# A change to a kernel

A Trainium2 kernel in raw Bass. Each change is traced through the code before it is run; then its result is given, and at the end why.

## The inputs

From the reference program:

~~~python
kernel_name = 'mk_gnn_ffn_d1_gnn_r8_b69f6c'
~~~

The reference program's inputs, by name, type and shape:

~~~text
x: float32 [6250, 256]
src: int32 [106250]
dst: int32 [106250]
edge_attr3_1x1: float32 [106250, 1, 1]
L0_gnn_W: float32 [256, 256]
L0_gnn_w_att_src: float32 [1, 4, 64]
L0_gnn_w_att_dst: float32 [1, 4, 64]
L0_ffn_Wr: float32 [256, 8]
L0_ffn_br: float32 [8]
L0_ffn_W1: float32 [8, 256, 256]
L0_ffn_b1: float32 [8, 256]
L0_ffn_g1: float32 [8, 256]
L0_ffn_be1: float32 [8, 256]
L0_ffn_m1: float32 [8, 256]
L0_ffn_v1: float32 [8, 256]
L0_ffn_W2: float32 [8, 256, 256]
L0_ffn_b2: float32 [8, 256]
L0_ffn_g2: float32 [8, 256]
L0_ffn_be2: float32 [8, 256]
L0_ffn_m2: float32 [8, 256]
L0_ffn_v2: float32 [8, 256]
L0_ffn_Wo: float32 [8, 256, 256]
L0_ffn_bo: float32 [8, 256]
~~~

## The kernel

This version passes the check below. Parts that the changes do not touch are left out, as marked.

~~~python
from contextlib import ExitStack
import concourse.bass as bass
from concourse import mybir
ALU = mybir.AluOpType
ACT = mybir.ActivationFunctionType
AX = mybir.AxisListType
# ... lines 7 to 13 stand in the diff
KC = D // P
H = 4
DH = D // H
ROW = D + H
ROWX = ROW + H
TE = 18
WIN = P * TE
TH = TE * H
EX = 8
SLOPE = 0.2
LN_EPS = 1e-5
BN_EPS = 1e-3
# ... lines 26 to 34 stand in the diff
        self.k, self.off = k, off
    @property
    def n(self):
        return self.off if isinstance(self.k, int) else self.k * 2 + self.off
    @property
    def half(self):
        return self.off // 2 if isinstance(self.k, int) else self.k + self.off // 2
    @property
    def par(self):
        return self.off % 2
    def begins(self, d):
# ... lines 46 to 53 stand in the diff
            first += 1
    turns = (hi - first) // 2
    if turns > 0:
# ... lines 57 to 64 stand in the diff
    def start(self, base):
        self.base, self.count = base, 0
    def did(self, ins):
        ins.then_inc(self.sem, 1)
        self.count += 1
    def settle(self, alone=None):
        self.eng.wait_ge(self.sem, self.base + self.count)
        if alone is not None:
            self.eng.sem_inc(alone, 1)
def gnn_ffn_kernel(nc, x, src, dst, dist, W, att_src, att_dst, Wr, br, W1, b1, g1, be1, m1, v1, W2, b2, g2, be2,
                   m2, v2, Wo, bo, out):
    N = x.shape[0]
    E = src.shape[0]
    TILES = N // NT
    NP = TILES // 2
    EB = E // NT
    assert NP * 2 * NT == N and EB * NT == E and TILES + 1 <= P and NP >= 4
    EPAD = (-(E + WIN)) % P
    PADDED = E + WIN + EPAD
    with ExitStack() as ctx:
        def sb(name, shape, dt=F32):
            return ctx.enter_context(nc.sbuf_tensor(name, shape, dt))
        def bank(name):
            return ctx.enter_context(nc.psum_tensor(name, [P, 512], F32))
        def sem(name):
            return ctx.enter_context(nc.semaphore(name))
        table = nc.dram_tensor("table", [N, ROW], F32, kind="Internal").ap()
        src_pad = nc.dram_tensor("src_pad", [PADDED], I32, kind="Internal").ap()
        dst_pad = nc.dram_tensor("dst_pad", [PADDED + P], I32, kind="Internal").ap()
        dist_pad = nc.dram_tensor("dist_pad", [PADDED], F32, kind="Internal").ap()
        ident = sb("ident", [P, P])
        iota_i = sb("iota_i", [P, NT], I32)
        iota = sb("iota", [P, NT])
# ... lines 98 to 100 left out
        node = sb("node", [P, TILES])
# ... lines 102 to 106 left out
        pad_fill = sb("pad_fill", [P, TE], I32)
        neg_fill = sb("neg_fill", [P, TE], I32)
        w1 = sb("w1", [P, EX * KC, D])
        w2 = sb("w2", [P, EX * KC, D])
        wo = sb("wo", [P, EX * KC, D])
# ... lines 112 to 118 stand in the diff
        wx = sb("wx", [P, KC, ROWX])
# ... lines 120 to 127 stand in the diff
        x_res = sb("x_res", [P, RING, 2, D])
        rel = sb("rel", [P, 2, TE, H])
        esrc = sb("esrc", [P, 2, TH])
        turned = sb("turned", [TH, 2, 2, P])
        change = sb("change", [TH, 2, P + 1])
# ... lines 133 to 151 stand in the diff
        rstd = sb("rstd", [P, 2])
        xn = sb("xn", [P, 2, D])
        x1 = sb("x1", [P, RING, 2, D])
        xT = sb("xT", [P, RING, KC, 2, NT])
        rsub = sb("rsub", [P, 2, EX])
# ... lines 157 to 162 left out
        h1 = sb("h1", [P, KC, 2, NT])
        h2 = sb("h2", [P, KC, 2, NT])
        bankA, bankB, bankC = bank("bankA"), bank("bankB"), bank("bankC")
        bankE = [bank("bankE0"), bank("bankE1")]
        bankH1, bankH2, bankY = bank("bankH1"), bank("bankH2"), bank("bankY")
        attn_in, small_in, pads_src = sem("attn_in"), sem("small_in"), sem("pads_src")
        weights_in = sem("weights_in")
        consts = sem("consts")
        dve_step = sem("dve_step")
        act_step = sem("act_step")
        fills = sem("fills")
        wx_ready, bn_turned, bn_sum, bn_root, bn_ready = (
            sem("wx_ready"), sem("bn_turned"), sem("bn_sum"), sem("bn_root"), sem("bn_ready"))
        t_x = [sem("t_x0"), sem("t_x1")]
        t_var, t_std, t_norm, t_turned, t_xT, t_ft, t_rows = (
            sem("t_var"), sem("t_std"), sem("t_norm"), sem("t_turned"), sem("t_xT"), sem("t_ft"), sem("t_rows"))
        t_stored = [sem("t_stored0"), sem("t_stored1")]
        p_in, p_first, p_coarse, p_block, p_fetched, p_row, p_flag, p_ready = (
            sem("p_in"), sem("p_first"), sem("p_coarse"), sem("p_block"), sem("p_fetched"), sem("p_row"),
            sem("p_flag"), sem("p_ready"))
# ... lines 183 to 194 stand in the diff
            sem("logit_ready"), sem("ex_ready"), sem("msg_ready"), sem("agg_done"))
        var_ready, std_ready, xn_ready, xT_done, xT_ready = (
            sem("var_ready"), sem("std_ready"), sem("xn_ready"), sem("xT_done"), sem("xT_ready"))
        route_done, rsub_ready, rexp_ready, gate_ready, gateT_done, gateT_kept = (
            sem("route_done"), sem("rsub_ready"), sem("rexp_ready"), sem("gate_ready"), sem("gateT_done"),
            sem("gateT_kept"))
        h1_done, h1_kept, h2_done, h2_kept, y_done, y_added = (
            sem("h1_done"), sem("h1_kept"), sem("h2_done"), sem("h2_kept"), sem("y_done"), sem("y_added"))
        out_stored = [sem("out_stored0"), sem("out_stored1")]
        table2 = nc.dram_tensor("table2", [N, ROW], F32, kind="Internal").ap()
        CH = -(-E // P)
        gp_rows = gath[:, 0, 0, 0, :]
# ... lines 207 to 211 left out
        gp_onehot = gath[:, 0, 1, 4, 0:NT]
        gp_onehot_t = gath[:, 0, 1, 5, 0:P]
        gp_nmax, gp_cmax, gp_zmax = (gath[:, 0, 1, 6, i * H:(i + 1) * H] for i in range(3))
        gp_edm = gath[:, 0, 1, 7, 0:2 * H]
# ... lines 216 to 222 left out
        max_in, max_rows, sum_in, sum_rows = sem("max_in"), sem("max_rows"), sem("sum_in"), sem("sum_rows")
        max_spread = sem("max_spread")
        max_free, sum_free, tile_go, res_free = sem("max_free"), sem("sum_free"), sem("tile_go"), sem("res_free")
        sum_masks, sum_edge, sum_logit, sum_ex, sum_msg, sum_agg = (
            sem("sum_masks"), sem("sum_edge"), sem("sum_logit"), sem("sum_ex"),
            sem("sum_msg"), sem("sum_agg"))
        res_ready, res_stored, gp_tables, gp_plan = sem("res_ready"), sem("res_stored"), sem("gp_tables"), sem("gp_plan")
        MAX_STEPS, SUM_STEPS, TILE_STEPS = 3, 5, 5
        def general(eng, path):
            eng.wait_ge(p_ready, 1)
            flag = eng.value_load(plan_i[0:1, P:P + 1], min_val=0, max_val=2 * P)
            with eng.If(flag > 0):
                path()
        xin = x_res
        xnt = x1
# ... lines 238 to 243 stand in the diff
        scr2 = spare[:, 2 * EB:3 * EB]
        att = spare[:, 3 * EB:3 * EB + 2 * D].rearrange("p (k c) -> p k c", k=2)
        att_prod = spare[:, 3 * EB + 2 * D:3 * EB + 3 * D]
        J = TILES + 1
        blk_i = sb("blk_i", [P, 1], I32)
# ... lines 249 to 259 left out
        def _(sp):
# ... lines 261 to 286 left out
            def path():
                sp.sem_inc(res_free, 1)
                with sp.Fori(0, TILES) as j:
                    sp.wait_ge(res_ready, j + 1)
                    sp.dma_start(table2[bass.ds(j * NT, NT), :], gp_res[0:NT, :]).then_inc(res_stored, 16)
                    sp.wait_ge(res_stored, j * 16 + 16)
                    sp.sem_inc(res_free, 1)
                sp.wait_ge(sum_free, TILES * CH + 1)
                sp.dma_start(table.rearrange("(a b) c -> a (b c)", a=NT), table2.rearrange("(a b) c -> a (b c)", a=NT)).then_inc(gp_tables, 16)
                sp.dma_start(src_pad[0:N].rearrange("(p j) -> p j", p=NT), ids_i[0:NT, :]).then_inc(gp_tables, 16)
                sp.dma_start(dst_pad[1:1 + N].rearrange("(p j) -> p j", p=NT), ids_i[0:NT, :]).then_inc(gp_tables, 16)
                sp.dma_start(dst_pad[1 + N:1 + N + WIN].rearrange("(a b) -> a b", a=P), neg_fill[:, 0:TE]).then_inc(gp_tables, 16)
                sp.dma_start(dist_pad[0:N].rearrange("(p j) -> p j", p=NT), ones[0:NT, 0:TILES]).then_inc(gp_tables, 16)
                sp.wait_ge(gp_tables, 16 * 5)
                sp.wait_ge(gp_plan, 1)
            general(sp, path)
            sp.nop().then_inc(setup_done, 1)
            def load_windows(g):
                for u in range(2):
                    first = sp.value_load(plan_i[0:1, bass.ds(g.n * 2 + u, 1)], min_val=0, max_val=E)
# ... lines 307 to 336 stand in the diff
            sp.wait_ge(out_stored[1], 16 * (NP // 2))
        @block.gpsimd
        def _(pool):
            pool.memset(ident[:], 1.0).then_inc(consts, 1)
            pool.memset(pad_fill[:], 0).then_inc(fills, 1)
# ... lines 342 to 347 left out
            pool.iota(iota_i[:], [[1, NT]], base=0, channel_multiplier=0).then_inc(consts, 1)
            pool.iota(base_i[:], [[NT, TILES]], base=0, channel_multiplier=0).then_inc(consts, 1)
# ... lines 350 to 355 left out
            def path():
# ... lines 357 to 395 left out
        def _(pe):
# ... lines 397 to 401 left out
            def turn_x(g):
# ... lines 403 to 405 left out
                for u in range(2):
                    for c in range(KC):
                        mm = pe.transpose(bankA[:, (u * KC + c) * NT:(u * KC + c + 1) * NT],
                                          xnt[0:NT, g.par, u, c * P:(c + 1) * P], ident[0:NT, 0:NT])
                mm.then_inc(t_turned, 1)
            def project(g):
# ... lines 412 to 414 left out
                for u in range(2):
                    for c in range(KC):
                        mm = pe.matmul(bankE[u][0:NT, 0:ROWX], xT[:, g.par, c, u, :], wx[:, c, :],
# ... lines 418 to 431 left out
            def turn_logits(g):
                pe.wait_ge(rel_ready, g.n + 1)
                pe.wait_ge(esrc_kept, g.n + 1)
                for u in range(2):
                    pe.transpose(bankA[0:TH, u * 2 * P:u * 2 * P + P], esrc[:, u, :], ident[:, :])
                    mm = pe.transpose(bankA[0:TH, u * 2 * P + P:(u + 1) * 2 * P],
                                      rel[:, u, :, :].rearrange("p t h -> p (t h)"), ident[:, :])
                mm.then_inc(turn_done, 1)
            def turn_back(g):
                pe.wait_ge(seg_done, g.n + 1)
                for u in range(2):
                    pe.transpose(bankB[:, (u * 2) * TH:(u * 2 + 1) * TH], scan_end[:, u, :], ident[0:TH, 0:TH])
                    mm = pe.transpose(bankB[:, (u * 2 + 1) * TH:(u * 2 + 2) * TH], change[:, u, 1:P + 1],
                                      ident[0:TH, 0:TH])
                mm.then_inc(back_done, 1)
            def to_nodes(g):
                pe.wait_ge(onehot_ready, g.n + 1)
# ... lines 449 to 472 stand in the diff
                pe.wait_ge(xn_ready, g.n * 2 + 2)
                for u in range(2):
                    for c in range(KC):
                        mm = pe.transpose(bankA[:, (c * 2 + u) * NT:(c * 2 + u + 1) * NT],
                                          xn[0:NT, u, c * P:(c + 1) * P], ident[0:NT, 0:NT])
                mm.then_inc(xT_done, 1)
            def route(g):
                pe.wait_ge(xT_ready, g.n + 1)
                for u in range(2):
                    o = bankC[0:NT, ROUTE + u * EX:ROUTE + (u + 1) * EX]
                    for c in range(KC):
                        pe.matmul(o, xT[:, g.par, c, u, :], wr[:, c, :], start=(c == 0), stop=False)
                    mm = pe.matmul(o, ones[0:1, 0:NT], br_row[0:1, :], start=False, stop=True)
                mm.then_inc(route_done, 1)
            def turn_gate(f):
                pe.wait_ge(gate_ready, f.n + 1)
                for u in range(2):
                    mm = pe.transpose(bankC[0:EX, u * NT:(u + 1) * NT], gate[0:NT, u, :], ident[0:NT, 0:NT])
                mm.then_inc(gateT_done, 1)
            def out_bias(f):
                pe.wait_ge(gateT_kept, f.n + 1)
                if not f.begins(1):
                    pe.wait_ge(y_added, f.n * YS)
# ... lines 496 to 543 stand in the diff
                    pe.sem_inc(passed, 1)
                    with pe.Fori(0, CH) as i:
                        pe.wait_ge(max_rows, i * 16 + 16)
                        for h in range(H):
                            mm = pe.matmul(bankA[0:NT, h * P:(h + 1) * P], gp_rows[:, D + h:D + h + 1].broadcast_to([P, NT]),
                                           ident[:, :], start=True, stop=True)
                        mm.then_inc(max_spread, 1)
                    with pe.Fori(0, CH) as i:
                        pe.wait_ge(sum_masks, j * CH + i + 1)
                        pe.matmul(bankB[:, 0:2 * H], gp_onehot_t[0:NT, :], gp_edm[0:NT, :], start=True, stop=True).then_inc(sum_edge, 1)
                        pe.wait_ge(sum_msg, j * CH + i + 1)
                        pe.matmul(bankE[0][0:NT, 0:ROW], gp_onehot[:, :], gp_rows[:, :], start=True, stop=True).then_inc(sum_agg, 1)
            general(pe, path)
            pe.wait_ge(weights_in, 16 * 3)
            body(None, Pair(0, 0))
            over_pairs(pe, 0, NP - 1, lambda f: body(f, f + 1), peel=1)
            body(Pair(0, NP - 1), None)
        @block.scalar
        def _(act):
            act.dma_start(wr[:], Wr.rearrange("(c k) e -> k c e", k=P)).then_inc(small_in, 16)
            act.dma_start(br_row[:], br.rearrange("(a e) -> a e", a=1)).then_inc(small_in, 16)
            act.dma_start(bo_rows[:], bo).then_inc(small_in, 16)
            for l, params in enumerate(((b1, g1, be1, m1, v1), (b2, g2, be2, m2, v2))):
                for i, prm in enumerate(params):
                    act.dma_start(bn_rows[16 * i:16 * i + 16, l, :], prm.rearrange("e (c k) -> (e c) k", k=P)).then_inc(small_in, 16)
# ... lines 569 to 605 left out
            def keep_esrc(g):
                act.wait_ge(rows_in[g.par], (g.half + 1) * PER_ROWS)
                act.activation(esrc[:].rearrange("p u (t h) -> p (u t) h", h=H),
                               gath[:, g.par, :, :, D:ROW].rearrange("p u t h -> p (u t) h"), ACT.Copy).then_inc(esrc_kept, 1)
# ... lines 610 to 619 stand in the diff
            def root1(g, u):
                act.wait_ge(var_ready, g.n * 2 + u + 1)
                act.activation(std[0:NT, u:u + 1], mv[0:NT, u, 1:2], ACT.Sqrt, bias=eps_ln[0:NT, :]).then_inc(std_ready, 1)
            def keep_x1T(g):
                act.wait_ge(xT_done, g.n + 1)
                act.activation(xT[:, g.par, :, :, :].rearrange("p c u n -> p (c u n)"), bankA[:, 0:2 * KC * NT], ACT.Copy).then_inc(xT_ready, 1)
            def exp_route(f):
                act.wait_ge(rsub_ready, f.n + 1)
                act.activation(rexp[0:NT, :, :], rsub[0:NT, :, :], ACT.Exp).then_inc(rexp_ready, 1)
            def keep_gate(f):
                act.wait_ge(gateT_done, f.n + 1)
                act.activation(gate_t[:].rearrange("e u n -> e (u n)"), bankC[0:EX, 0:2 * NT], ACT.Copy).then_inc(gateT_kept, 1)
            def relu(f, e, l, done, target, source):
                act.wait_ge(done, f.n * EX + e + 1)
                kept = h1_kept if l == 0 else h2_kept
                for hc in range(KC):
                    ins = act.activation(target[:, hc, :, :].rearrange("p u n -> p (u n)"),
# ... lines 637 to 639 left out
                ins.then_inc(kept, 1)
            def relu1(f, e):
                if e or not f.begins(1):
                    act.wait_ge(h2_done, f.n * EX + e)
                relu(f, e, 0, h1_done, h1, bankH1)
            def relu2(f, e):
                if e or not f.begins(1):
# ... lines 647 to 668 stand in the diff
                        act.wait_ge(sum_logit, j * CH + i + 1)
                        act.activation(gp_rows[:, D:ROW], gp_l, ACT.Exp).then_inc(sum_ex, 1)
            general(act, path)
            act.wait_ge(bn_ready, 1)
# ... lines 673 to 676 left out
        def _(dve):
# ... lines 678 to 685 left out
            for c in range(KC):
                for k in range(2):
                    own.did(dve.tensor_tensor(att_prod, wx[:, c, 0:D], att[:, k, :], ALU.mult))
                    own.settle()
                    ins = dve.tensor_reduce(wx[:, c, D + k * H:D + (k + 1) * H],
# ... lines 691 to 699 left out
            def norm(g):
                own.start(fixed + g.n * 2)
                dve.wait_ge(t_x[g.par], (g.half + 1) * 16)
                for u in range(2):
                    ins = dve.bn_stats(stats[0:NT, u, :], xin[0:NT, g.par, u, :])
                own.did(ins)
                own.settle(alone=passed)
                for u in range(2):
                    ins = dve.bn_aggr(mv[0:NT, u, :], stats[0:NT, u, :])
# ... lines 709 to 841 left out
            def shift_dst(g):
                dve.wait_ge(win_in[g.par], (g.half + 1) * PER_WIN)
                for u in range(2):
                    ins = dve.tensor_scalar(rel[:, u, :, :], dst_win[:, g.par, u, :].unsqueeze(2).broadcast_to([P, TE, H]),
                                            base[:, bass.ds(g.n * 2 + u, 1)], None,
                                            ALU.subtract)
                ins.then_inc(rel_ready, 1)
            def segments(g):
                dve.wait_ge(turn_kept, g.n + 1)
                own.did(dve.tensor_tensor(change[:, :, 1:P], turned[:, :, 1, 1:P], turned[:, :, 1, 0:P - 1], ALU.not_equal))
                own.settle()
                own.did(dve.tensor_scalar(reset[:], change[:, :, 0:P], -BIG, None, ALU.mult))
                own.settle()
                for u in range(2):
                    ins = dve.tensor_tensor_scan(scan[:, u, :], reset[:, u, :], turned[:, u, 0, :], -BIG, ALU.add, ALU.max)
# ... lines 857 to 888 stand in the diff
                pair_dst = edst[0:NT, bass.ds(g.n * 2, 2), :]
                own.did(dve.tensor_tensor(zmax[0:NT], pair_dst, nmax[0:NT], ALU.add))
                dve.tensor_copy(edm[0:NT, :, 0:H], pair_dst)
# ... lines 892 to 900 stand in the diff
                own.did(dve.tensor_tensor(z[:], esrc[:].rearrange("p u (t h) -> p (u t) h", h=H),
                                          cols[:, :, 0, :], ALU.add))
                own.settle()
                own.did(dve.scalar_tensor_tensor(lz[:], z[:], SLOPE, z[:], ALU.mult, ALU.max))
# ... lines 905 to 913 left out
            def messages(g, u):
                rows = gath[:, g.par, u, :, 0:D].rearrange("p t (h c) -> p t h c", h=H)
                dve.tensor_tensor(rows, rows, wgt[:, u * TE:(u + 1) * TE, :].unsqueeze(3).broadcast_to([P, TE, H, DH]),
                                  ALU.mult).then_inc(msg_ready, 1)
            def residual(g, u):
                dve.wait_ge(agg_done, g.n * 2 + u + 1)
                own.did(dve.tensor_scalar(rden[0:NT, u, :], bankE[u][0:NT, D:ROW], TINY, None, ALU.max))
# ... lines 921 to 933 stand in the diff
                dve.bn_aggr(mv[0:NT, u, :], stats[0:NT, u, :]).then_inc(var_ready, 1)
            def norm1(g, u):
                dve.wait_ge(std_ready, g.n * 2 + u + 1)
                own.did(dve.reciprocal(rstd[0:NT, u:u + 1], std[0:NT, u:u + 1]))
                own.settle()
                dve.tensor_scalar(xn[0:NT, u, :], x1[0:NT, g.par, u, :], mv[0:NT, u, 0:1], rstd[0:NT, u:u + 1],
                                  ALU.subtract, ALU.mult).then_inc(xn_ready, 1)
# ... lines 941 to 954 left out
            def add_y(f, k):
# ... lines 956 to 959 left out
                if k == 0:
                    dve.wait_ge(gate_ready, f.n + 1)
                    dve.tensor_tensor(acc.rearrange("n u c -> n (u c)"), bankY[0:NT, :], acc.rearrange("n u c -> n (u c)"),
                                      ALU.add).then_inc(y_added, 1)
                    return
                for u in range(2):
                    ins = dve.scalar_tensor_tensor(acc[:, u, :], bankY[0:NT, u * D:(u + 1) * D], gate[0:NT, u, k - 1:k],
                                                   acc[:, u, :], ALU.mult, ALU.add)
                ins.then_inc(y_added, 1)
            before = own.base + own.count
            def body(f, g, first=0):
                own.start(before if f is None else before + GNN_STEPS + f.n * (GNN_STEPS + FFN_STEPS))
                def a(stage, *more):
                    if g is not None:
                        stage(g, *more)
                def b(stage, *more):
# ... lines 976 to 988 stand in the diff
                b(add_y, 3)
                a(weigh)
                a(messages, 0)
                b(add_y, 4)
                a(messages, 1)
# ... lines 994 to 1007 stand in the diff
       "L0_ffn_g2", "L0_ffn_be2", "L0_ffn_m2", "L0_ffn_v2", "L0_ffn_Wo", "L0_ffn_bo"]
def kernel(**inputs):
    import numpy as np
    import concourse.bacc as bacc
# ... lines 1012 to 1021 left out
~~~

## The check

Each version is built for the chip and then run in the instruction-level simulator with its race detector on. The run must end, and the outputs must be finite and agree with the reference within bounds. A version can fail by a data race, a semaphore race, a deadlock, NaN or inf, wrong values, a read of memory that it has not written, or a refusal by the build. The simulator fills memory that was never written with NaN and refuses most reads of bytes that still belong to an earlier tile.

## Change 1, to the kernel above

~~~diff
--- before.py
+++ after.py
@@ -7,7 +7,7 @@
 F32 = mybir.dt.float32
 I32 = mybir.dt.int32
 U32 = mybir.dt.uint32
-F32R = mybir.dt.float32r
+BF16 = mybir.dt.bfloat16
 P = 128
 NT = 125
 D = 256
@@ -26,9 +26,12 @@
 BIG = 1e37
 TINY = 1e-30
 RING = 2
-ROUTE = 2 * TE * 3 * H
+PARTS = 3
+NCOL = PARTS * H + 1
+ROUTE = 2 * TE * NCOL
 YS = EX + 1
-GNN_STEPS = 26
+SMALL_RUN = 6
+GNN_STEPS = 32
 FFN_STEPS = 3
 class Pair:
     def __init__(self, k, off):
@@ -46,8 +49,8 @@
         return isinstance(self.k, int) and self.off < d
     def __add__(self, d):
         return Pair(self.k, self.off + d)
-def over_pairs(eng, lo, hi, body, peel=0):
-    first = lo
+def over_pairs(eng, lo, hi, body, peel=0, tail=0):
+    first, hi = lo, hi - tail
     for n in range(peel):
         if first < hi:
             body(Pair(0, first))
@@ -57,8 +60,8 @@
         with eng.Fori(0, turns) as k:
             body(Pair(k, first))
             body(Pair(k, first + 1))
-    if (hi - first) % 2:
-        body(Pair(0, hi - 1))
+    for n in range(hi - (hi - first) % 2, hi + tail):
+        body(Pair(0, n))
 class Chain:
     def __init__(self, eng, sem):
         self.eng, self.sem, self.base, self.count = eng, sem, 0, 0
@@ -112,7 +115,6 @@
         wr = sb("wr", [P, KC, EX])
         br_row = sb("br_row", [1, EX])
         bo_rows = sb("bo_rows", [EX, D])
-        bn_rows = sb("bn_rows", [5 * EX * KC, 2, P])
         bn_cols = sb("bn_cols", [P, 2, 5, EX * KC])
         bn_scale = sb("bn_scale", [P, 2, EX * KC])
         bn_shift = sb("bn_shift", [P, 2, EX * KC])
@@ -120,8 +122,10 @@
         edst = sb("edst", [P, TILES, H])
         plan_i = sb("plan_i", [1, P + 1], I32)
         gath = sb("gath", [P, RING, 2, TE, ROW])
-        onehot = sb("onehot", [P, 2, TE, NT], F32R)
-        onehot_t = sb("onehot_t", [P, 2, WIN], F32R)
+        onehot = sb("onehot", [P, 2, TE, NT])
+        onehot_b = sb("onehot_b", [P, 2, TE, NT], BF16)
+        onehot_t = sb("onehot_t", [P, 2, WIN], BF16)
+        dst_row = sb("dst_row", [P, WIN], I32)
         src_win = sb("src_win", [P, RING, 2, TE], U32)
         dst_win = sb("dst_win", [P, RING, 2, TE], I32)
         dist_win = sb("dist_win", [P, RING, 2, TE])
@@ -133,19 +137,19 @@
         reset = sb("reset", [TH, 2, P])
         scan = sb("scan", [TH, 2, P])
         scan_end = sb("scan_end", [TH, 2, P])
-        ends = sb("ends", [P, 2, 3, TH], F32R)
-        nmask = sb("nmask", [P, 2, TH])
+        ends = sb("ends", [P, 2, TE, NCOL], BF16)
+        ends_rest = sb("ends_rest", [P, 2, TE, H])
+        nmask = sb("nmask", [P, 2 * TE, 1])
         nval = sb("nval", [P, 2, TH])
         nmax = sb("nmax", [P, 2, H])
         zmax = sb("zmax", [P, 2, H])
         edm = sb("edm", [P, 2, 2 * H])
-        edm_hi = sb("edm_hi", [P, 2, 2 * H], F32R)
-        edm_lo = sb("edm_lo", [P, 2, 2 * H], F32R)
+        edm_rest = sb("edm_rest", [P, 2, 2 * H])
+        edm_parts = sb("edm_parts", [P, PARTS, 2, 2 * H], BF16)
         z = sb("z", [P, 2 * TE, H])
         lz = sb("lz", [P, 2 * TE, H])
         wgt = sb("wgt", [P, 2 * TE, H])
         rden = sb("rden", [P, 2, H])
-        aggn = sb("aggn", [P, 2, D])
         stats = sb("stats", [P, 2, 6])
         mv = sb("mv", [P, 2, 2])
         std = sb("std", [P, 2])
@@ -183,12 +187,12 @@
         setup_done = sem("setup_done")
         passed = sem("passed")
         win_in = [sem("win_in0"), sem("win_in1")]
-        dstT_in = sem("dstT_in")
+        dst_row_in = sem("dst_row_in")
         rows_in = [sem("rows_in0"), sem("rows_in1")]
         esrc_kept = sem("esrc_kept")
-        ends_ready = sem("ends_ready")
-        rel_ready, turn_done, turn_kept, seg_done, back_done, back_kept = (
-            sem("rel_ready"), sem("turn_done"), sem("turn_kept"), sem("seg_done"), sem("back_done"), sem("back_kept"))
+        ends_ready, onehot_kept = sem("ends_ready"), sem("onehot_kept")
+        rel_ready, turn_done, turn_kept, seg_done, back_done = (
+            sem("rel_ready"), sem("turn_done"), sem("turn_kept"), sem("seg_done"), sem("back_done"))
         onehot_ready, onehotT_ready, nodes_done, edm_ready, edge_done = (
             sem("onehot_ready"), sem("onehotT_ready"), sem("nodes_done"), sem("edm_ready"), sem("edge_done"))
         logit_ready, ex_ready, msg_ready, agg_done = (
@@ -238,6 +242,7 @@
         ft_rows = gath[:, 0, 0, 0:4, :].rearrange("p (r u) c -> p r u c", r=2)
         dst_all = gath[:, 1, 0, :, :].rearrange("p t c -> p (t c)")[:, 0:EB].bitcast(I32)
         dst_prev = gath[:, 1, 1, :, :].rearrange("p t c -> p (t c)")[:, 0:EB].bitcast(I32)
+        bn_rows = gath[:, 1, 0, :, :].rearrange("p t c -> p (t c)")[:, EB:EB + 2 * P].rearrange("p (l c) -> p l c", l=2)
         spare = gath[:, 0, 1, :, :].rearrange("p t c -> p (t c)")
         blk = spare[:, 0:EB].bitcast(I32)
         scr = spare[:, EB:2 * EB]
@@ -307,30 +312,32 @@
                     for buf, dram, off in ((src_win, src_pad.bitcast(U32), 0), (dst_win, dst_pad, 1), (dist_win, dist_pad, 0)):
                         sp.dma_start(buf[:, g.par, u, :], dram[bass.ds(first + off, WIN)].rearrange("(p t) -> p t", t=TE)).then_inc(win_in[g.par], 16)
                 sp.dma_start(x_res[0:NT, g.par, :, :], x_pairs[g.n]).then_inc(win_in[g.par], 16)
-            def load_dstT(g):
-                for u in range(2):
-                    first = sp.value_load(plan_i[0:1, bass.ds(g.n * 2 + u, 1)], min_val=0, max_val=E)
-                    sp.dma_start(onehot_t[:, u, :].bitcast(I32),
-                                 dst_pad[bass.ds(first + 1, WIN)].rearrange("(a t) -> a t", a=1).broadcast_to([P, WIN])).then_inc(dstT_in, 16)
+            def load_dst_row(g, u):
+                if not g.begins(1) or u:
+                    sp.wait_ge(onehotT_ready, g.n * 2 + u)
+                    sp.sem_inc(passed, 1)
+                first = sp.value_load(plan_i[0:1, bass.ds(g.n * 2 + u, 1)], min_val=0, max_val=E)
+                sp.dma_start(dst_row[:], dst_pad[bass.ds(first + 1, WIN)].rearrange("(a t) -> a t", a=1).broadcast_to([P, WIN])
+                             ).then_inc(dst_row_in, 16)
             def store(f):
                 sp.wait_ge(y_added, f.n * YS + YS)
                 sp.sem_inc(passed, 1)
                 sp.dma_start(out_pairs[f.n], x1[0:NT, f.par, :, :]).then_inc(out_stored[f.par], 16)
             load_windows(Pair(0, 0))
-            load_dstT(Pair(0, 0))
+            load_dst_row(Pair(0, 0), 0)
             load_windows(Pair(0, 1))
-            sp.wait_ge(edge_done, 1)
-            load_dstT(Pair(0, 1))
+            load_dst_row(Pair(0, 0), 1)
+            load_dst_row(Pair(0, 1), 0)
             def turn(f):
                 sp.wait_ge(agg_done, f.n * 2 + 2)
                 sp.wait_ge(xn_ready, f.n * 2 + 2)
                 sp.sem_inc(passed, 1)
                 load_windows(f + 2)
-                sp.wait_ge(edge_done, f.n + 2)
-                sp.sem_inc(passed, 1)
-                load_dstT(f + 2)
+                load_dst_row(f + 1, 1)
+                load_dst_row(f + 2, 0)
                 store(f)
             over_pairs(sp, 0, NP - 2, turn)
+            load_dst_row(Pair(0, NP - 1), 1)
             store(Pair(0, NP - 2))
             store(Pair(0, NP - 1))
             sp.wait_ge(out_stored[0], 16 * ((NP + 1) // 2))
@@ -449,24 +456,29 @@
                 pe.wait_ge(ends_ready, g.n + 1)
                 for u in range(2):
                     for t in range(TE):
-                        col = (u * TE + t) * 3 * H
-                        mm = pe.matmul(bankC[0:NT, col:col + 3 * H], onehot[:, u, t, :],
-                                       ends[:, u, :, t * H:(t + 1) * H], start=True, stop=True)
-                mm.then_inc(nodes_done, 1)
+                        col = (u * TE + t) * NCOL
+                        mm = pe.matmul(bankC[0:NT, col:col + NCOL], onehot_b[:, u, t, :], ends[:, u, t, :],
+                                       start=True, stop=True)
+                        if u * TE + t == 2 * TE - 1:
+                            mm.then_inc(nodes_done, 1)
+                        yield
             def to_edges(g):
-                pe.wait_ge(onehotT_ready, g.n + 1)
+                pe.wait_ge(onehotT_ready, g.n * 2 + 2)
                 pe.wait_ge(edm_ready, g.n + 1)
                 for u in range(2):
                     for t in range(TE):
                         col = (u * TE + t) * 2 * H
-                        for part in (edm_hi, edm_lo):
-                            mm = pe.matmul(bankB[:, col:col + 2 * H], onehot_t[0:NT, u, t:WIN:TE], part[0:NT, u, :],
-                                           start=(part is edm_hi), stop=(part is edm_lo))
-                mm.then_inc(edge_done, 1)
+                        for part in range(PARTS):
+                            mm = pe.matmul(bankB[:, col:col + 2 * H], onehot_t[0:NT, u, t:WIN:TE], edm_parts[0:NT, part, u, :],
+                                           start=(part == 0), stop=(part == PARTS - 1))
+                        if u * TE + t == 2 * TE - 1:
+                            mm.then_inc(edge_done, 1)
+                        yield
             def aggregate(g, u):
+                pe.wait_ge(onehot_kept, g.n * 2 + u + 1)
                 pe.wait_ge(msg_ready, g.n * 2 + u + 1)
                 for t in range(TE):
-                    mm = pe.matmul(bankE[u][0:NT, 0:ROW], onehot[:, u, t, :].bitcast(F32), gath[:, g.par, u, t, :],
+                    mm = pe.matmul(bankE[u][0:NT, 0:ROW], onehot[:, u, t, :], gath[:, g.par, u, t, :],
                                    start=(t == 0), stop=(t == TE - 1))
                 mm.then_inc(agg_done, 1)
             def turn_x1(g):
@@ -496,48 +508,68 @@
                 for u in range(2):
                     mm = pe.matmul(bankY[0:NT, u * D:(u + 1) * D], gate_t[:, u, :], bo_rows[:, :], start=True, stop=True)
                 mm.then_inc(y_done, 1)
-            def layer(weights, e, operand, target):
+            def layer(weights, e, operand, target, between):
                 for hc in range(KC):
                     for c in range(KC):
                         mm = pe.matmul(target[:, hc * 2 * NT:(hc + 1) * 2 * NT],
                                        weights[:, e * KC + c, hc * P:(hc + 1) * P], operand(c),
                                        start=(c == 0), stop=(c == KC - 1))
+                        if hc * KC + c < KC * KC - 1:
+                            between()
                 return mm
-            def layer1(f, e):
+            def layer1(f, e, between):
                 if e or not f.begins(1):
                     pe.wait_ge(h1_kept, f.n * EX + e)
-                layer(w1, e, lambda c: xT[:, f.par, c, :, :].rearrange("p u n -> p (u n)"), bankH1).then_inc(h1_done, 1)
-            def layer2(f, e):
+                layer(w1, e, lambda c: xT[:, f.par, c, :, :].rearrange("p u n -> p (u n)"), bankH1, between).then_inc(h1_done, 1)
+            def layer2(f, e, between):
                 pe.wait_ge(h1_kept, f.n * EX + e + 1)
                 if e or not f.begins(1):
                     pe.wait_ge(h2_kept, f.n * EX + e)
-                layer(w2, e, lambda c: h1[:, c, :, :].rearrange("p u n -> p (u n)"), bankH2).then_inc(h2_done, 1)
-            def layer3(f, e):
+                layer(w2, e, lambda c: h1[:, c, :, :].rearrange("p u n -> p (u n)"), bankH2, between).then_inc(h2_done, 1)
+            def layer3(f, e, between):
                 pe.wait_ge(h2_kept, f.n * EX + e + 1)
                 pe.wait_ge(y_added, f.n * YS + e + 1)
                 for u in range(2):
                     for c in range(KC):
                         mm = pe.matmul(bankY[0:NT, u * D:(u + 1) * D], h2[:, c, u, :], wo[:, e * KC + c, :],
                                        start=(c == 0), stop=(c == KC - 1))
+                        if u * KC + c < 2 * KC - 1:
+                            between()
                 mm.then_inc(y_done, 1)
+            def nothing():
+                pass
             def body(f, g):
-                attention = {0: lambda: turn_logits(g), 1: lambda: turn_back(g), 2: lambda: to_nodes(g),
-                             3: lambda: to_edges(g), 5: lambda: aggregate(g, 0), 6: lambda: aggregate(g, 1),
-                             8: lambda: turn_x1(g), 9: lambda: route(g)}
                 for s in range(EX + 2):
+                    if g is not None and s == 0:
+                        turn_logits(g)
+                    if g is not None and s == 1:
+                        turn_back(g)
+                    if f is not None and s == 2:
+                        out_bias(f)
+                    small = to_nodes(g) if g is not None and s == 2 else to_edges(g) if g is not None and s == 3 else iter(())
+                    def between():
+                        for _ in range(SMALL_RUN):
+                            next(small, None)
                     if f is not None:
                         if s < EX:
-                            layer1(f, s)
-                        if s == 0:
+                            layer1(f, s, nothing)
+                        if s == 1:
                             turn_gate(f)
-                        if s == 1:
-                            out_bias(f)
                         if 1 <= s <= EX:
-                            layer2(f, s - 1)
+                            layer2(f, s - 1, between)
                         if s >= 2:
-                            layer3(f, s - 2)
-                    if g is not None and s in attention:
-                        attention[s]()
+                            layer3(f, s - 2, between)
+                    for _ in small:
+                        pass
+                    if g is not None:
+                        if s == 5:
+                            aggregate(g, 0)
+                        if s == 6:
+                            aggregate(g, 1)
+                        if s == 8:
+                            turn_x1(g)
+                        if s == 9:
+                            route(g)
             def path():
                 with pe.Fori(0, TILES) as j:
                     pe.wait_ge(tile_go, j + 1)
@@ -610,10 +642,11 @@
             def keep_turned(g):
                 act.wait_ge(turn_done, g.n + 1)
                 act.activation(turned[:].rearrange("r u k e -> r (u k e)"), bankA[0:TH, 0:4 * P], ACT.Copy).then_inc(turn_kept, 1)
-            def keep_back(g):
-                act.wait_ge(back_done, g.n + 1)
-                act.activation(ends[:, :, 0:2, :].rearrange("p u k c -> p u (k c)"),
-                               bankB[:, 0:4 * TH].rearrange("p (u c) -> p u c", u=2), ACT.Copy).then_inc(back_kept, 1)
+            def keep_onehot(g, u):
+                act.wait_ge(onehot_ready, g.n + 1)
+                if not g.begins(1):
+                    act.wait_ge(agg_done, g.n * 2)
+                act.activation(onehot[:, u, :, :], onehot_b[:, u, :, :], ACT.Copy).then_inc(onehot_kept, 1)
             def exp_logits(g):
                 act.wait_ge(logit_ready, g.n + 1)
                 act.activation(gath[:, g.par, :, :, D:ROW].rearrange("p u t h -> p (u t) h"), lz[:, :, :], ACT.Exp).then_inc(ex_ready, 1)
@@ -647,22 +680,31 @@
                     act.wait_ge(y_done, f.n * YS + e + (1 if e else 0))
                 relu(f, e, 1, h2_done, h2, bankH2)
             def body(f, g):
-                attention = {0: lambda: keep_turned(g), 1: lambda: keep_back(g), 4: lambda: exp_logits(g),
-                             6: lambda: root1(g, 0), 7: lambda: root1(g, 1), 8: lambda: keep_x1T(g)}
-                if f is not None:
-                    exp_route(f)
-                if g is not None:
-                    keep_esrc(g)
                 for s in range(EX + 2):
+                    if g is not None:
+                        if s == 0:
+                            keep_esrc(g)
+                            keep_turned(g)
+                        if s == 4:
+                            exp_logits(g)
+                        if s == 7:
+                            root1(g, 0)
+                        if s == 8:
+                            root1(g, 1)
                     if f is not None:
+                        if s == 0:
+                            exp_route(f)
+                        if s < EX:
+                            relu1(f, s)
                         if s == 1:
                             keep_gate(f)
-                        if s < EX:
-                            relu1(f, s)
                         if 1 <= s <= EX:
                             relu2(f, s - 1)
-                    if g is not None and s in attention:
-                        attention[s]()
+                    if g is not None:
+                        if s in (2, 3):
+                            keep_onehot(g, s - 2)
+                        if s == 8:
+                            keep_x1T(g)
             def path():
                 with act.Fori(0, TILES) as j:
                     with act.Fori(0, CH) as i:
@@ -857,32 +899,39 @@
                 own.did(ins)
                 own.settle()
                 dve.tensor_tensor(scan_end[:], scan[:], change[:, :, 1:P + 1], ALU.mult).then_inc(seg_done, 1)
-            def low_maxima(g):
-                dve.wait_ge(back_kept, g.n + 1)
-                dve.tensor_tensor(ends[:, :, 2, :], bankB[:, 0:4 * TH].rearrange("p (u k c) -> p u k c", u=2, k=2)[:, :, 0, :],
-                                  ends[:, :, 0, :].bitcast(F32), ALU.subtract).then_inc(ends_ready, 1)
+            def in_parts(whole, rest, parts, done):
+                own.did(dve.tensor_copy(parts[0], whole))
+                own.settle()
+                own.did(dve.tensor_tensor(rest, whole, parts[0], ALU.subtract))
+                own.settle()
+                own.did(dve.tensor_copy(parts[1], rest))
+                own.settle()
+                dve.tensor_tensor(parts[2], rest, parts[1], ALU.subtract).then_inc(done, 1)
+            def split_maxima(g):
+                dve.wait_ge(back_done, g.n + 1)
+                back = bankB[:, 0:4 * TH].rearrange("p (u k t h) -> p u k t h", u=2, k=2, h=H)
+                dve.tensor_copy(ends[:, :, :, PARTS * H], back[:, :, 1, :, 0])
+                in_parts(back[:, :, 0, :, :], ends_rest[:], [ends[:, :, :, i * H:(i + 1) * H] for i in range(PARTS)], ends_ready)
             def make_onehot(g):
-                if not g.begins(1):
-                    dve.wait_ge(agg_done, g.n * 2)
-                for u in range(2):
-                    ins = dve.tensor_tensor(onehot[:, u, :, :], iota[:].unsqueeze(1).broadcast_to([P, TE, NT]),
+                dve.wait_ge(rel_ready, g.n + 1)
+                for u in range(2):
+                    ins = dve.tensor_tensor(onehot_b[:, u, :, :], iota[:].unsqueeze(1).broadcast_to([P, TE, NT]),
                                             rel[:, u, :, 0:1].broadcast_to([P, TE, NT]), ALU.is_equal)
                 ins.then_inc(onehot_ready, 1)
-            def make_onehot_t(g):
-                dve.wait_ge(dstT_in, g.n * 32 + 32)
-                for u in range(2):
-                    ins = dve.tensor_scalar(onehot_t[0:NT, u, :], onehot_t[0:NT, u, :].bitcast(I32),
-                                            node[0:NT, bass.ds(g.n * 2 + u, 1)], None, ALU.is_equal)
-                ins.then_inc(onehotT_ready, 1)
+            def make_onehot_t(g, u):
+                dve.wait_ge(dst_row_in, g.n * 32 + u * 16 + 16)
+                dve.tensor_scalar(onehot_t[0:NT, u, :], dst_row[0:NT, :], node[0:NT, bass.ds(g.n * 2 + u, 1)], None,
+                                  ALU.is_equal).then_inc(onehotT_ready, 1)
             def node_maxima(g):
                 dve.wait_ge(nodes_done, g.n + 1)
-                cols = bankC[0:NT, 0:2 * TE * 3 * H].rearrange("n (c k h) -> n c k h", k=3, h=H)
-                flat = [a[0:NT].rearrange("n u (t h) -> n (u t) h", h=H) for a in (nmask, nval)]
-                own.did(dve.tensor_scalar(flat[0], cols[:, :, 1, :], -1.0, BIG, ALU.add, ALU.mult))
-                own.settle()
-                own.did(dve.tensor_tensor(flat[1], cols[:, :, 2, :], flat[0], ALU.add))
-                own.settle()
-                own.did(dve.tensor_tensor(flat[1], cols[:, :, 0, :], flat[1], ALU.add))
+                cols = bankC[0:NT, 0:2 * TE * NCOL].rearrange("n (c k) -> n c k", k=NCOL)
+                flat = nval[0:NT].rearrange("n u (t h) -> n (u t) h", h=H)
+                own.did(dve.tensor_scalar(nmask[0:NT], cols[:, :, PARTS * H:NCOL], -1.0, BIG, ALU.add, ALU.mult))
+                own.settle()
+                own.did(dve.tensor_tensor(flat, cols[:, :, 2 * H:3 * H], nmask[0:NT].broadcast_to([NT, 2 * TE, H]), ALU.add))
+                for part in (1, 0):
+                    own.settle()
+                    own.did(dve.tensor_tensor(flat, cols[:, :, part * H:(part + 1) * H], flat, ALU.add))
                 own.settle()
                 own.did(dve.tensor_reduce(nmax[0:NT], nval[0:NT].rearrange("n u (t h) -> n u h t", h=H), AX.X, ALU.max))
                 own.settle()
@@ -892,9 +941,7 @@
                 own.settle()
                 own.did(dve.scalar_tensor_tensor(edm[0:NT, :, H:2 * H], zmax[0:NT], SLOPE, zmax[0:NT], ALU.mult, ALU.max))
                 own.settle()
-                own.did(dve.tensor_copy(edm_hi[0:NT], edm[0:NT]))
-                own.settle()
-                dve.tensor_tensor(edm_lo[0:NT], edm[0:NT], edm_hi[0:NT].bitcast(F32), ALU.subtract).then_inc(edm_ready, 1)
+                in_parts(edm[0:NT], edm_rest[0:NT], [edm_parts[0:NT, i] for i in range(PARTS)], edm_ready)
             def logits(g):
                 dve.wait_ge(edge_done, g.n + 1)
                 cols = bankB[:, 0:2 * TE * 2 * H].rearrange("p (c k h) -> p c k h", k=2, h=H)
@@ -921,13 +968,13 @@
                 own.settle()
                 own.did(dve.reciprocal(rden[0:NT, u, :], rden[0:NT, u, :]))
                 own.settle()
-                own.did(dve.tensor_tensor(aggn[0:NT, u, :].rearrange("n (h c) -> n h c", h=H),
+                if not g.begins(2):
+                    dve.wait_ge(out_stored[g.par], g.half * 16)
+                own.did(dve.tensor_tensor(x1[0:NT, g.par, u, :].rearrange("n (h c) -> n h c", h=H),
                                           bankE[u][0:NT, 0:D].rearrange("n (h c) -> n h c", h=H),
                                           rden[0:NT, u, :].unsqueeze(2).broadcast_to([NT, H, DH]), ALU.mult))
-                if not g.begins(2):
-                    dve.wait_ge(out_stored[g.par], g.half * 16)
-                own.settle()
-                own.did(dve.tensor_tensor(x1[0:NT, g.par, u, :], aggn[0:NT, u, :], x_res[0:NT, g.par, u, :], ALU.add))
+                own.settle()
+                own.did(dve.tensor_tensor(x1[0:NT, g.par, u, :], x1[0:NT, g.par, u, :], x_res[0:NT, g.par, u, :], ALU.add))
                 own.settle()
                 own.did(dve.bn_stats(stats[0:NT, u, :], x1[0:NT, g.par, u, :]))
                 own.settle(alone=passed)
@@ -976,13 +1023,15 @@
                     if f is not None:
                         stage(f, *more)
                 b(gates)
-                a(shift_dst)
+                if f is None:
+                    shift_dst(g)
+                    make_onehot(g)
                 a(segments)
-                a(make_onehot)
-                a(low_maxima)
+                a(split_maxima)
+                a(make_onehot_t, 0)
                 b(add_y, 0)
-                a(make_onehot_t)
                 b(add_y, 1)
+                a(make_onehot_t, 1)
                 a(node_maxima)
                 b(add_y, 2)
                 a(logits)
@@ -994,14 +1043,17 @@
                 b(add_y, 5)
                 a(residual, 0)
                 a(norm1, 0)
+                b(add_y, 6)
                 a(residual, 1)
                 a(norm1, 1)
-                b(add_y, 6)
                 b(add_y, 7)
+                if g is not None and not (g.begins(NP) and g.off == NP - 1):
+                    shift_dst(g + 1)
+                    make_onehot(g + 1)
                 b(add_y, 8)
                 assert own.count == GNN_STEPS * (g is not None) + FFN_STEPS * (f is not None), own.count
             body(None, Pair(0, 0))
-            over_pairs(dve, 0, NP - 1, lambda f: body(f, f + 1), peel=1)
+            over_pairs(dve, 0, NP - 1, lambda f: body(f, f + 1), peel=1, tail=1)
             body(Pair(0, NP - 1), None)
 INS = ["x", "src", "dst", "edge_attr3_1x1", "L0_gnn_W", "L0_gnn_w_att_src", "L0_gnn_w_att_dst", "L0_ffn_Wr", "L0_ffn_br",
        "L0_ffn_W1", "L0_ffn_b1", "L0_ffn_g1", "L0_ffn_be1", "L0_ffn_m1", "L0_ffn_v1", "L0_ffn_W2", "L0_ffn_b2",
~~~

### Trace

1. Hunks in order.
- Types: F32R goes, BF16 comes.
- Constants: PARTS=3, NCOL=13, ROUTE=2\*18\*13=468, GNN_STEPS 26→32.
- `over_pairs` gains `tail`.
- SBUF: `bn_rows` leaves; `onehot` becomes fp32; `onehot_b`, bf16 `onehot_t`, `dst_row`, bf16 `ends`, `ends_rest`, `edm_rest`, `edm_parts` come; `aggn` goes.
- Semaphores: `dst_row_in` and `onehot_kept` replace `dstT_in` and `back_kept`.
- `bn_rows` becomes a view of `gath[:, 1, 0]`.
- SP: one `dst_row` buffer, loaded per half.
- PE: `to_nodes` and `to_edges` become generators run between FFN matmuls; `turn_gate` moves to s=1, `out_bias` to s=2 ahead of `to_nodes`.
- ACT: `keep_back` goes, `keep_onehot` comes, body reordered.
- DVE: three-part splits, in-place `x1`, `shift_dst`/`make_onehot` moved one pair ahead, `tail=1`.

2. `over_pairs` on DVE, lo=0, hi=NP-1, peel=1, tail=1. hi becomes NP-2, body 0 is peeled, and the Fori covers pairs from 1. The last loop is `range(hi - (hi-first)%2, hi+tail)`. With NP=8: hi=6, first=1, turns=2 covers 1..4, range(5,7) gives 5 and 6. Every pair runs once. The last has g=Pair(0,NP-1), where `g.begins(NP) and g.off == NP - 1` suppresses the look-ahead; no symbolic g reaches it.

3. Step count. Splitting maxima adds 3 `did`s. `node_maxima` had nmask, two adds, reduce, zmax, edm, copy = 7; it now has nmask, three adds, reduce, zmax, edm = 7, plus 3 from `in_parts`. Residual keeps 5. 26+3+3=32, so the assert holds.

4. `dst_row` trips. SP loads (0,0) without a wait (dst_row_in 16), (0,1) after onehotT_ready≥1 (32), (1,0) after ≥2 (48). turn(0) loads (1,1) after ≥3 and (2,0) after ≥4. DVE waits `g.n * 32 + u * 16 + 16`: 16, 32, 48, 64. Only one load is in flight, so the mixing of partial DMA increments that the Trainium skill's DMA page warns of cannot occur. The last turn loads (NP-1,0); `load_dst_row(Pair(0, NP - 1), 1)` completes the set.

5. Can SP starve the look-ahead? `shift_dst(f+2)` needs windows f+2, loaded in turn(f) before its row loads, after agg_done and xn_ready of f. The previous turn ends in store(f-1), needing add_y 8 of body f-1, which follows no wait on windows f+2. For pair 1, windows are issued before any blocked row load. No cycle.

6. Does `make_onehot(g+1)` overwrite `onehot_b` while ACT or PE still reads pair g? DVE is past `residual(g, 1)`, which waits `agg_done, g.n*2+2`. `aggregate` waited `onehot_kept`, so both ACT copies are done; `to_nodes` precedes it on PE. The same chain covers `rel` against `turn_logits`. `onehot` itself is guarded by ACT's `agg_done, g.n * 2`.

7. Window reuse: load_windows(f+2) rewrites `dst_win[f.par]` and `x_res[f.par]`; shift_dst(f) is far behind and both residuals precede xn_ready. `x1` is now written one operation earlier, but the out_stored wait moved with it.

8. bankC. `turn_gate` writes columns 0..249 of rows 0..7; `to_nodes` writes 0..467; route uses 468..483, below 512. `to_nodes(g)` comes after `out_bias(f)`, whose `gateT_kept` wait ends ACT's read, so no collision as described in the Trainium skill's PSUM page. DVE's route read ends before gate_ready, awaited by `turn_gate`. Node reads follow nodes_done and precede edm_ready, well before route(g).

9. bankB. turn_back(g) waits seg_done, which DVE gives after logits(g-1). split_maxima reads the bank; `to_edges` waits edm_ready, later on DVE. Each three-part group closes before the next start in bankB, and the interleaved matmuls use H2 or Y. A start flag clears only its own bank.

10. Deadlock over a middle body. PE s=2: out_bias, layer1(2), layer2(1) with to_nodes, layer3(0). DVE: segments, split, row half 0, add_y 0 (out_bias), add_y 1 (layer3(0)), row half 1, node_maxima. Row half 1 needs a load waiting only on half 0. PE s=3 to_edges waits edm_ready; DVE reaches it with s=2 work alone. ACT's exp_logits at the front of s=4 needs logits, behind add_y 2 = layer3(1) in s=3, which needs relu2(1) of s=2. aggregate(0) at s=5 needs messages 0, behind add_y 3 = layer3(2) in s=4. aggregate(1) at s=6 needs add_y 4, layer3(3) in s=5. root1(0) at s=7 needs add_y 5, layer3(4) in s=6; root1(1) at s=8 needs add_y 6, layer3(5) in s=7. layer3(6) in s=8 needs y_added through add_y 6. turn_x1 follows. Everything points back in time.

11. s=0: keep_turned precedes exp_route. turn_logits(g) needs rel_ready, given in the previous DVE body, and esrc_kept just before it on ACT. Not blocked by gates(f).

12. Operands and values. Three bf16 parts hold an fp32 mantissa; one-hot columns select at most one end, so sums are exact. `parts[2]` is written bf16 from a DVE subtract, one PSUM input at most. The flag in column 12 gives (flag-1)\*BIG, 0 or -1e37. Both matmul operands are bf16 in nodes and edges, both fp32 in aggregate. `back` splits 288 as u,k,18,4; shapes agree.

13. Space. Changes: +9000 onehot_b, +9216 dst_row, −9216 onehot_t, −792 ends, +576 ends_rest, −432 nmask, +32 edm pieces, −2048 aggn, −1024 bn_rows: about +5.3 KB. The printed tensors sum to roughly 200 KiB of the 208; some declarations are left out, so the total cannot be formed.

14. `bn_rows` in `gath`: columns EB..EB+255 of slot 1, beside `dst_all`; printed setup views otherwise lie in slot 0 or `gath[:, 1, 1]`. The view has 128 partitions where the tensor had 80, and only 80 are filled. The transposes reading it, and the gather that reuses slot 1, are in lines left out; a full-partition slice there would meet unwritten bytes. No printed line decides this.

15. Weighing: no fault is found on printed lines. The riskiest new access is the early write of `onehot_b`, closed by residual's `dve.wait_ge(agg_done, g.n * 2 + u + 1)` with `pe.wait_ge(onehot_kept, ...)`. Residual risk sits in the `bn_rows` alias and in space. The forecast is a pass.

Verdict before the run: it passes the check (chance of passing: 71 in 100).

### Result

The version passed the check.

## Why change 1 passed

A near version failed with a data race:

~~~text
PsumBankConflict: PSUM bank conflict (core 0): Activation READ(bankB) and the earlier DVE READ(bankB) both use PSUM bank 1, partitions 0-31, and nothing orders them: the earlier instruction is DVE instruction #222 and engine Activation is only synchronized with DVE instructions through #221.
Prior Instruction I-4380 : DVE TensorCopy wait:S[back_done]>=1 out=[dt.bfloat16@ends_set:[[468, 128], [13, 36], [1, 4]]] in=[dt.float32@bankB_set:[[512, 128], [144, 2], [1, 72]]]  update:S[dve_step]++1
[cut]
~~~

From that version to this one (the hunks that bear on the fault; one other is left out):

~~~diff
--- before.py
+++ after.py
@@ -191,5 +191,5 @@
         rows_in = [sem("rows_in0"), sem("rows_in1")]
         esrc_kept = sem("esrc_kept")
-        ends_ready, marks_ready, onehot_kept = sem("ends_ready"), sem("marks_ready"), sem("onehot_kept")
+        ends_ready, onehot_kept = sem("ends_ready"), sem("onehot_kept")
         rel_ready, turn_done, turn_kept, seg_done, back_done = (
             sem("rel_ready"), sem("turn_done"), sem("turn_kept"), sem("seg_done"), sem("back_done"))
@@ -454,5 +454,4 @@
             def to_nodes(g):
                 pe.wait_ge(onehot_ready, g.n + 1)
-                pe.wait_ge(marks_ready, g.n + 1)
                 pe.wait_ge(ends_ready, g.n + 1)
                 for u in range(2):
@@ -628,8 +643,4 @@
                 act.wait_ge(turn_done, g.n + 1)
                 act.activation(turned[:].rearrange("r u k e -> r (u k e)"), bankA[0:TH, 0:4 * P], ACT.Copy).then_inc(turn_kept, 1)
-            def keep_marks(g):
-                act.wait_ge(back_done, g.n + 1)
-                act.activation(ends[:, :, :, PARTS * H], bankB[:, 0:4 * TH].rearrange("p (u k t h) -> p u k t h", u=2, k=2, h=H)[:, :, 1, :, 0],
-                               ACT.Copy).then_inc(marks_ready, 1)
             def keep_onehot(g, u):
                 act.wait_ge(onehot_ready, g.n + 1)
@@ -675,6 +686,4 @@
                             keep_esrc(g)
                             keep_turned(g)
-                        if s == 1:
-                            keep_marks(g)
                         if s == 4:
                             exp_logits(g)
@@ -901,6 +910,7 @@
             def split_maxima(g):
                 dve.wait_ge(back_done, g.n + 1)
-                in_parts(bankB[:, 0:4 * TH].rearrange("p (u k t h) -> p u k t h", u=2, k=2, h=H)[:, :, 0, :, :],
-                         ends_rest[:], [ends[:, :, :, i * H:(i + 1) * H] for i in range(PARTS)], ends_ready)
+                back = bankB[:, 0:4 * TH].rearrange("p (u k t h) -> p u k t h", u=2, k=2, h=H)
+                dve.tensor_copy(ends[:, :, :, PARTS * H], back[:, :, 1, :, 0])
+                in_parts(back[:, :, 0, :, :], ends_rest[:], [ends[:, :, :, i * H:(i + 1) * H] for i in range(PARTS)], ends_ready)
             def make_onehot(g):
                 dve.wait_ge(rel_ready, g.n + 1)
~~~

The place that could most easily have broken is bankB after `turn_back`. `split_maxima` waits `back_done`, then one engine makes both kinds of read: `dve.tensor_copy(ends[:, :, :, PARTS * H], back[:, :, 1, :, 0])` takes the marks, and `in_parts(back[:, :, 0, :, :], ...)` takes the maxima. Both sit in the VectorE queue, so no second engine reads the bank in that window. `to_edges` rewrites it only after `edm_ready`, later on the same queue.

The near version gave the marks to ScalarE. `keep_marks` waited only `back_done`, as `split_maxima` did, so nothing ordered the two reads. The message names them: an Activation read and the earlier DVE TensorCopy read of bankB, bank 1, partitions 0-31. That copy has `wait:S[back_done]>=1` and updates `dve_step`, so it is likely the first copy of `in_parts`. Removing `keep_marks` and `marks_ready` removes the pair.

The rule is from the Trainium skill's PSUM page and the message agrees: two engines on one bank and quadrant collide, reads against reads included. In the kernel before the change, `back_kept` ordered ScalarE's `keep_back` before VectorE's `low_maxima`.

On a chip. No chip run of this version is shown, and a pass in the simulator leaves that open.

The trace in hindsight. The forecast was right. Step 9 comes nearest to the cause: it closes bankB by `seg_done` and "`to_edges` waits edm_ready, later on DVE". It does not state that marks and maxima are now read by one engine, nor that a second reader without an edge would collide; step 15 ranks `onehot_b` riskiest instead. The recounts hold: 26+3+3=32, +5312 bytes, columns 468 to 483, and range(5,7) for NP=8. Steps 13 and 14 rested on left-out lines; the pass settles both doubts for the build and simulator: the tensors fit, and the `bn_rows` alias caused no reported unwritten read or race.

To carry over. When a change splits or moves evacuation reads of one PSUM bank between VectorE and ScalarE, check that an edge orders the two engines' reads, since waiting on the same producer semaphore does not.
